# First full version of a batched graph-attention layer: five hand-synchronised engine programs with split-fp16 matmuls, a three-bank PSUM ring and next-batch work overlapped with the current batch

A Trainium2 kernel in raw Bass, reviewed for correctness before it was run.

## The reference

~~~python
import numpy as np
import jax
import jax.numpy as jnp
def _softmax(x, axis=-1):
    return jax.nn.softmax(x, axis=axis)
def _gelu(x):
    return jax.nn.gelu(x, approximate=True)
def _silu(x):
    return jax.nn.silu(x)
def _sigmoid(x):
    return jax.nn.sigmoid(x)
def _layernorm(x, axis=-1, eps=1e-05):
    m = jnp.mean(x, axis=axis, keepdims=True)
    v = jnp.var(x, axis=axis, keepdims=True)
    return (x - m) / jnp.sqrt(v + eps)
def _scatter_add(tgt, idx, src, axis=0):
    return tgt.at[idx].add(src)
def _segment_sum(src, seg, n):
    return jax.ops.segment_sum(src, seg, n)
kernel_name = 'mk_adj_preln_d1_adj_r2_c011bf'
def setup_inputs(seed: int=0):
    np.random.seed(seed)
    _w = jnp.asarray
    def _rec_inputs():
        import jax
        import jax.numpy as jnp
        _gk = jax.random.key(seed)
        x = 7.22e-05 + 1 * jax.random.normal(jax.random.fold_in(_gk, 1), (8, 1024, 512), jnp.float32)
        _w = (1.0 + jnp.arange(1024, dtype=jnp.float32)) ** (-0.5)
        _w = _w / _w.mean()
        _pij = jnp.clip(0.00390625 * _w[:, None] * _w[None, :], 0.0, 1.0)
        _a = jax.random.uniform(jax.random.fold_in(_gk, 2), (1024, 1024)) < _pij
        _a = jnp.logical_or(_a, jnp.eye(1024, dtype=bool))
        _af = _a.astype(jnp.float32)
        adj = _af
        return (x, adj)
    x, adj = _rec_inputs()
    def _L0_gnn_setup():
        import jax, jax.numpy as jnp
        import numpy as np
        EPS = 1e-08
        def _row_stochastic_causal(A, causal_mask):
            A = A * causal_mask
            deg = jnp.maximum(A.sum(axis=-1, keepdims=True), EPS)
            return A / deg
        key = jax.random.key(seed)
        k = jax.random.split(key, 5)
        B, N, D = (4, 1024, 512)
        s = 1.0 / np.sqrt(D)
        h = jax.random.normal(k[0], (B, N, D), dtype=jnp.float32)
        W_lang = jax.random.normal(k[1], (D, D), dtype=jnp.float32) * s
        W_grav = jax.random.normal(k[2], (D, D), dtype=jnp.float32) * s
        W_V = jax.random.normal(k[3], (D, D), dtype=jnp.float32) * s
        W_O = jax.random.normal(k[4], (D, D), dtype=jnp.float32) * s
        causal_mask = jnp.tril(jnp.ones((N, N), dtype=jnp.float32))
        gate_logit = jnp.zeros((), jnp.float32)
        log_sigma = jnp.zeros((), jnp.float32)
        return {'h': h, 'causal_mask': causal_mask, 'W_lang': W_lang, 'W_grav': W_grav, 'W_V': W_V, 'W_O': W_O, 'gate_logit': gate_logit, 'log_sigma': log_sigma}
    _L0_gnn_all = _L0_gnn_setup()
    _L0_gnn_in = {k: v for k, v in _L0_gnn_all.items() if k in ('W_lang', 'W_grav', 'W_V', 'W_O', 'gate_logit', 'log_sigma')}
    del _L0_gnn_all
    return {'x': x, 'adj': adj, 'L0_gnn_W_lang': _L0_gnn_in['W_lang'], 'L0_gnn_W_grav': _L0_gnn_in['W_grav'], 'L0_gnn_W_V': _L0_gnn_in['W_V'], 'L0_gnn_W_O': _L0_gnn_in['W_O'], 'L0_gnn_gate_logit': _L0_gnn_in['gate_logit'], 'L0_gnn_log_sigma': _L0_gnn_in['log_sigma']}
def reference(x, adj, L0_gnn_W_lang, L0_gnn_W_grav, L0_gnn_W_V, L0_gnn_W_O, L0_gnn_gate_logit, L0_gnn_log_sigma):
    import jax
    import jax.numpy as jnp
    def _L0_gnn_ref(h, causal_mask, W_lang, W_grav, W_V, W_O, gate_logit, log_sigma):
        import jax, jax.numpy as jnp
        import numpy as np
        EPS = 1e-08
        def _row_stochastic_causal(A, causal_mask):
            A = A * causal_mask
            deg = jnp.maximum(A.sum(axis=-1, keepdims=True), EPS)
            return A / deg
        z_l = jnp.einsum('bnd,ed->bne', h, W_lang)
        z_g = jnp.einsum('bnd,ed->bne', h, W_grav)
        v = jnp.einsum('bnd,ed->bne', h, W_V)
        N = h.shape[-2]
        not_eye = 1.0 - jnp.eye(N, dtype=h.dtype)
        zn = z_l / jnp.maximum(jnp.linalg.norm(z_l, axis=-1, keepdims=True), EPS)
        A_l = jnp.maximum(jnp.einsum('bnd,bmd->bnm', zn, zn), 0.0) * not_eye
        sq = jnp.sum(z_g * z_g, axis=-1, keepdims=True)
        d2 = jnp.maximum(sq + jnp.swapaxes(sq, -1, -2) - 2.0 * jnp.einsum('bnd,bmd->bnm', z_g, z_g), 0.0)
        sigma = jnp.exp(log_sigma)
        A_g = jnp.exp(-d2 / (2.0 * sigma * sigma)) * not_eye
        K_l = _row_stochastic_causal(A_l, causal_mask)
        K_g = _row_stochastic_causal(A_g, causal_mask)
        w_l = jax.nn.sigmoid(gate_logit)
        K = w_l * K_l + (1.0 - w_l) * K_g
        out = jnp.einsum('bnm,bmd->bnd', K, v)
        return jnp.einsum('bnd,ed->bne', out, W_O)
    h = jnp.maximum(_layernorm(x, axis=-1), 0.0)
    x = x + _L0_gnn_ref(h, adj, L0_gnn_W_lang, L0_gnn_W_grav, L0_gnn_W_V, L0_gnn_W_O, L0_gnn_gate_logit, L0_gnn_log_sigma)
    return x
_drawn_inputs = setup_inputs
def setup_inputs(seed=0):
    import zlib
    import numpy as np
    out = dict(_drawn_inputs(seed))
    spreads = {}
    factors = {}
    for name, (base, spread) in spreads.items():
        noise = np.random.default_rng([zlib.crc32(name.encode()), seed]).standard_normal(out[name].shape)
        drawn = base * np.exp(spread * noise) if base else spread * noise
        out[name] = jnp.asarray(drawn.astype(out[name].dtype))
    for name, factor in factors.items():
        out[name] = (out[name] * factor).astype(out[name].dtype)
    return out
~~~

## The kernel

A first version; none has passed the check yet.

The kernel computes the layer norm, both Gram matrices, the masked row-stochastic mix and the output projection for eight batches, with all semaphores written by hand. W_O and W_V are folded into one matrix. Each fp32 operand of the large products is held as a high and a low fp16 part and multiplied in three passes. Only the upper triangle of each symmetric Gram matrix is computed, and the lower blocks come from transposes. While batch b is being computed, the h and z tiles of batch b+1 pass through the same three ring banks.

~~~python
from contextlib import ExitStack
import numpy as np
import concourse.bass as bass
from concourse import mybir
F32 = mybir.dt.float32
F16 = mybir.dt.float16
I32 = mybir.dt.int32
ALU = mybir.AluOpType
ACT = mybir.ActivationFunctionType
AX = mybir.AxisListType
P = 128
BANK = 512
H_SCALE = 2.0
W_SCALE = 16.0
K_SCALE = 1024.0
LN_EPS = 1e-5
EPS = 1e-8
HI, LO = 0, 1
L, G = 0, 1
PASSES = ((HI, HI), (HI, LO), (LO, HI))
def gnn_kernel(nc, x, adj, w_lang, w_grav, w_v, w_o, gate_logit, log_sigma, out):
    B, N, D = x.shape
    T = N // P
    KC = D // P
    HALF = N // BANK
    HB = BANK // P
    ZT = 2 * KC * HALF
    ROW_AT = [sum(T - r for r in range(i)) for i in range(T + 1)]
    off_pieces = []
    for i in range(T - 1):
        for m in (L, G):
            j = i + 1
            while j < T:
                n = min(HB, T - j)
                off_pieces.append((m, i, j, n))
                j += n
    OFF = len(off_pieces)
    def ends_row(k):
        return k == OFF - 1 or off_pieces[k + 1][1] != off_pieces[k][1]
    raw_pieces = []
    for i in range(1, T):
        for m in (L, G):
            for j in range(0, i, HB):
                raw_pieces.append((m, i, j, min(HB, i - j)))
    RAW = len(raw_pieces)
    DG = 2 * T // HB
    RW = 2 * HALF
    def order(last):
        seq = [("diag", k) for k in range(DG)] + [("v", k) for k in range(T)] + [("row", k) for k in range(RW)]
        for k in range(OFF):
            seq.append(("off", k))
            if not last and k % 2 == 1 and k // 2 < T:
                seq.append(("h", k // 2))
        if not last:
            seq += [("z", k) for k in range(ZT)]
        return seq
    PM = 3
    assert len(order(False)) % PM == 0 and (T + ZT) % PM == 0
    with ExitStack() as ctx:
        def sb(name, shape, dt=F32):
            return ctx.enter_context(nc.sbuf_tensor(name, shape, dt))
        def sem(name):
            return ctx.enter_context(nc.semaphore(name))
        bank = [ctx.enter_context(nc.psum_tensor(f"bank{i}", [P, BANK], F32)) for i in range(8)]
        ring_bank, raw_bank, kt_bank, kv_bank = bank[0:3], bank[3:5], bank[5:7], bank[7]
        ident = sb("ident", [P, P])
        ones = sb("ones", [P, P])
        W = [sb(f"W{i}", [P, 2, KC, D], F16) for i in range(3)]
        adjm = sb("adjm", [P, T, N])
        hT = sb("hT", [P, 2, KC, N], F16)
        zT = [sb(f"zT{m}", [P, 2, KC, N], F16) for m in (L, G)]
        v = sb("v", [P, 2, T, D], F16)
        tri = sb("tri", [P, 2, ROW_AT[T] * P])
        masked = sb("masked", [P, 2, 2, N])
        KT = sb("KT", [P, 2, 2, T, P], F16)
        rows = sb("rows", [P, 2, N])
        xl = sb("xl", [P, 2, D])
        xr = sb("xr", [P, 4, D])
        stats = sb("stats", [P, 2, 6])
        mv = sb("mv", [P, 2, 2])
        ln = sb("ln", [P, 2, 4])
        half_neg = sb("half_neg", [P, 1])
        ln_eps = sb("ln_eps", [P, 1])
        h_scale = sb("h_scale", [P, 1])
        h_scale_neg = sb("h_scale_neg", [P, 1])
        half_pos = sb("half_pos", [P, T])
        sq = sb("sq", [P, 2, T])
        nrm = sb("nrm", [P, T])
        col = sb("col", [P, 2, T])
        spare = sb("spare", [P, 1])
        part = sb("part", [P, T, 2, 3])
        deg = sb("deg", [P, 2, 2])
        wr = sb("wr", [P, 2, 2])
        wmax = sb("wmax", [P, 3])
        wall = sb("wall", [P, 3])
        wpow = sb("wpow", [P, 3])
        winv = sb("winv", [P, 3])
        wsc = sb("wsc", [P, 3])
        wun = sb("wun", [P, 3])
        gs = sb("gs", [P, 2])
        gexp = sb("gexp", [P, 2])
        gtmp = sb("gtmp", [P, 4])
        wk = sb("wk", [P, 2])
        beta = sb("beta", [P, 1])
        vun = sb("vun", [P, 1])
        w_raw = [tri[:, L, i * KC * D:(i + 1) * KC * D].rearrange("p (c d) -> p c d", c=KC) for i in range(2)] + \
                [tri[:, G, i * KC * D:(i + 1) * KC * D].rearrange("p (c d) -> p c d", c=KC) for i in range(2)]
        woT = masked[:, L, :, :].rearrange("p a n -> p (a n)").rearrange("p (c d) -> p c d", c=KC)
        wvo = masked[:, G, :, :].rearrange("p a n -> p (a n)").rearrange("p (c d) -> p c d", c=KC)
        w_loaded = [sem(f"w_loaded{i}") for i in range(4)]
        adj_loaded, gs_loaded = sem("adj_loaded"), sem("gs_loaded")
        consts_ready, ident_ready, adj_ready = sem("consts_ready"), sem("ident_ready"), sem("adj_ready")
        wmax_ready, wall_ready, wscale_ready = sem("wmax_ready"), sem("wall_ready"), sem("wscale_ready")
        wt_full, wt_hi, wt_lo = sem("wt_full"), sem("wt_hi"), sem("wt_lo")
        woT_ready, wvo_full, wvo_ready = sem("woT_ready"), sem("wvo_full"), sem("wvo_ready")
        gexp_ready, scal_ready = sem("gexp_ready"), sem("scal_ready")
        xl_loaded = [sem(f"xl_loaded{i}") for i in range(2)]
        xr_loaded = [sem(f"xr_loaded{i}") for i in range(4)]
        stored = [sem(f"stored{i}") for i in range(4)]
        stats_ready, ln_ready, h_ready = sem("stats_ready"), sem("ln_ready"), sem("h_ready")
        full = {k: sem(f"{k}_full") for k in ("diag", "v", "row", "off", "h", "z")}
        hi_ready = {k: sem(f"{k}_hi") for k in ("v", "h", "z")}
        lo_ready = {k: sem(f"{k}_lo") for k in ("v", "h", "z")}
        diag_copied, row_copied, off_done = sem("diag_copied"), sem("row_copied"), sem("off_done")
        sq_ready, nrm_ready, rowdiag_ready = sem("sq_ready"), sem("nrm_ready"), sem("rowdiag_ready")
        corner_done, exp_ready = sem("corner_done"), sem("exp_ready")
        raw_full, raw_masked = sem("raw_full"), sem("raw_masked")
        wr_ready, lscaled, k_ready = sem("wr_ready"), sem("lscaled"), sem("k_ready")
        kt_full, kt_hi, kt_lo = sem("kt_full"), sem("kt_hi"), sem("kt_lo")
        kv_full, out_ready = sem("kv_full"), sem("out_ready")
        pool_step, vec_step = sem("pool_step"), sem("vec_step")
        COUNT = {"diag": DG, "v": T, "row": RW, "off": OFF, "h": T, "z": ZT}
        FREED = {"diag": diag_copied, "v": lo_ready["v"], "row": row_copied, "off": off_done,
                 "h": lo_ready["h"], "z": lo_ready["z"]}
        def nth(per_batch, b, i):
            return b * per_batch + (i + 1)
        def batch_of(kind, b):
            return b + 1 if kind in ("h", "z") else b
        def ring(last):
            seq = order(last)
            where = {}
            for g, piece in enumerate(seq):
                before = seq[g - PM] + (0,) if g >= PM else ("z", ZT - PM + g, -1)
                where[piece] = (ring_bank[g % PM], before)
            return where
        RING = {last: ring(last) for last in (False, True)}
        first = [("h", k) for k in range(T)] + [("z", k) for k in range(ZT)]
        FIRST = {p: (ring_bank[g % PM], first[g - PM] + (-1,) if g >= PM else None) for g, p in enumerate(first)}
        def tri_at(m, i, j, n):
            at = (ROW_AT[i] + j - i) * P
            return tri[:, m, at:at + n * P]
        def z_tile(k):
            return k // (KC * HALF), k // HALF % KC, k % HALF
        def split_target(kind, k, p):
            if kind == "v":
                return v[:, p, k, :]
            if kind == "h":
                return hT[:, p, :, k * P:(k + 1) * P]
            m, e, hf = z_tile(k)
            return zT[m][:, p, e, hf * BANK:(hf + 1) * BANK]
        def split_source(kind, bank_):
            return bank_[:, :].rearrange("p (k n) -> p k n", k=KC) if kind == "h" else bank_[:, :]
        block = ctx.enter_context(nc.Block())
        @block.sync
        def _(sp):
            def load_xl(b, i):
                sp.dma_start(xl[:, i % 2, :], x[b, i * P:(i + 1) * P, :]).then_inc(xl_loaded[i % 2], 16)
            def load_xr(b, i):
                sp.dma_start(xr[:, i % 4, :], x[b, i * P:(i + 1) * P, :]).then_inc(xr_loaded[i % 4], 16)
            def store(b, i):
                sp.wait_ge(out_ready, nth(T, b, i))
                sp.dma_start(out[b, i * P:(i + 1) * P, :], xr[:, i % 4, :]).then_inc(stored[i % 4], 16)
            sources = (w_lang, w_grav, w_o, w_v)
            sp.dma_start(w_raw[0], sources[0].rearrange("(c p) d -> p c d", p=P)).then_inc(w_loaded[0], 16)
            load_xl(0, 0)
            load_xl(0, 1)
            for i in range(1, 4):
                sp.dma_start(w_raw[i], sources[i].rearrange("(c p) d -> p c d", p=P)).then_inc(w_loaded[i], 16)
            sp.dma_start(gs[:, 0:1], bass.AP(gate_logit.tensor, 0, [[0, P], [1, 1]])).then_inc(gs_loaded, 16)
            sp.dma_start(gs[:, 1:2], bass.AP(log_sigma.tensor, 0, [[0, P], [1, 1]])).then_inc(gs_loaded, 16)
            sp.dma_start(adjm[:, :, :], adj.rearrange("(t p) m -> p t m", p=P)).then_inc(adj_loaded, 16)
            for i in range(2, T):
                sp.wait_ge(full["h"], i - 1)
                load_xl(0, i)
            for i in range(4):
                load_xr(0, i)
            def batch(b, last):
                if not last:
                    for i in range(T):
                        sp.wait_ge(full["h"], nth(T, b, T + i - 2))
                        load_xl(b + 1, i)
                for i in range(T):
                    store(b, i)
                    if i + 4 < T or not last:
                        sp.wait_ge(stored[i % 4], 16 * nth(T // 4, b, i // 4))
                        if i + 4 < T:
                            load_xr(b, i + 4)
                        else:
                            load_xr(b + 1, i + 4 - T)
            with sp.Fori(0, B - 1) as b:
                batch(b, False)
            batch(B - 1, True)
            for j in range(4):
                sp.wait_ge(stored[j], 16 * B * T // 4)
        @block.gpsimd
        def _(pool):
            nc.gpsimd.memset(ones[:, :], 1.0)
            nc.gpsimd.memset(half_neg[:, :], -0.5)
            nc.gpsimd.memset(half_pos[:, :], 0.5)
            nc.gpsimd.memset(ln_eps[:, :], LN_EPS)
            nc.gpsimd.memset(h_scale[:, :], H_SCALE)
            nc.gpsimd.memset(h_scale_neg[:, :], -H_SCALE)
            nc.gpsimd.memset(ident[:, :], 0.0).then_inc(consts_ready, 1)
            pool.wait_ge(consts_ready, 1)
            nc.gpsimd.affine_select(out=ident[:, :], in_=ident[:, :], compare_op=ALU.not_equal, fill=1.0, base=0,
                                    pattern=[[-1, P]], channel_multiplier=1).then_inc(ident_ready, 1)
            steps = [0]
            def step(ins):
                steps[0] += 1
                ins.then_inc(pool_step, 1)
                return steps[0]
            def layernorm(b, i):
                s = ln[:, i % 2, :]
                pool.wait_ge(stats_ready, nth(T, b, i))
                k = step(nc.gpsimd.tensor_tensor(s[:, 0:1], mv[:, i % 2, 1:2], ln_eps[:, :], ALU.add))
                pool.wait_ge(pool_step, base(b) + k)
                k = step(nc.gpsimd.tensor_tensor(s[:, 0:1], s[:, 0:1], half_neg[:, :], ALU.pow))
                pool.wait_ge(pool_step, base(b) + k)
                nc.gpsimd.tensor_tensor(s[:, 1:2], s[:, 0:1], h_scale[:, :], ALU.mult)
                k = step(nc.gpsimd.tensor_tensor(s[:, 2:3], s[:, 0:1], h_scale_neg[:, :], ALU.mult))
                pool.wait_ge(pool_step, base(b) + k)
                nc.gpsimd.tensor_tensor(s[:, 3:4], mv[:, i % 2, 0:1], s[:, 2:3], ALU.mult).then_inc(ln_ready, 1)
            def base(b):
                return b * (3 * T)
            for i in range(T):
                layernorm(0, i)
                if i == 1:
                    for w in range(3):
                        pool.wait_ge(wmax_ready, w + 1)
                        nc.gpsimd.partition_all_reduce(wall[:, w:w + 1], wmax[:, w:w + 1], P,
                                                       bass.bass_isa.ReduceOp.max).then_inc(wall_ready, 1)
            pool.wait_ge(adj_loaded, 16)
            for i in range(T):
                d = adjm[:, i, i * P:(i + 1) * P]
                nc.gpsimd.affine_select(out=d, in_=d, compare_op=ALU.not_equal, fill=0.0, base=0,
                                        pattern=[[-1, P]], channel_multiplier=1).then_inc(adj_ready, 1)
            def batch(b, last):
                pool.wait_ge(sq_ready, nth(1, b, 0))
                nc.gpsimd.tensor_tensor(nrm[:, :], sq[:, L, :], half_pos[:, :], ALU.pow).then_inc(nrm_ready, 1)
                if not last:
                    steps[0] = 0
                    for i in range(T):
                        layernorm(b + 1, i)
            with pool.Fori(0, B - 1) as b:
                batch(b, False)
            batch(B - 1, True)
        @block.scalar
        def _(act):
            def high(kind, b, k, where):
                act.wait_ge(full[kind], nth(COUNT[kind], b, k))
                nc.scalar.activation(split_target(kind, k, HI), split_source(kind, where), ACT.Copy).then_inc(hi_ready[kind], 1)
            def make_h(b, i):
                act.wait_ge(ln_ready, nth(T, b, i))
                nc.scalar.activation(xl[:, i % 2, :], xl[:, i % 2, :], ACT.Relu, bias=ln[:, i % 2, 3:4],
                                     scale=ln[:, i % 2, 1:2]).then_inc(h_ready, 1)
            act.wait_ge(gs_loaded, 32)
            nc.scalar.activation(gexp[:, 0:1], gs[:, 0:1], ACT.Exp, scale=-1.0)
            nc.scalar.activation(gexp[:, 1:2], gs[:, 1:2], ACT.Exp).then_inc(gexp_ready, 1)
            for w in range(2):
                act.wait_ge(wscale_ready, w + 1)
                for k in range(KC):
                    act.wait_ge(wt_full, w * KC + k + 1)
                    nc.scalar.activation(W[w][:, HI, k, :], bank[w * KC + k][:, :], ACT.Copy,
                                         scale=wsc[:, w:w + 1]).then_inc(wt_hi, 1)
            for k in range(KC):
                act.wait_ge(wt_full, 2 * KC + k + 1)
                nc.scalar.activation(woT[:, k, :], bank[k][:, :], ACT.Copy).then_inc(woT_ready, 1)
            for k in range(KC):
                act.wait_ge(wvo_full, k + 1)
                nc.scalar.activation(wvo[:, k, :], bank[KC + k][:, :], ACT.Copy).then_inc(wvo_ready, 1)
            make_h(0, 0)
            make_h(0, 1)
            for i in range(T):
                high("h", 0, i, FIRST["h", i][0])
                if i + 2 < T:
                    make_h(0, i + 2)
            act.wait_ge(wscale_ready, 3)
            for k in range(KC):
                nc.scalar.activation(W[2][:, HI, k, :], wvo[:, k, :], ACT.Copy, scale=wsc[:, 2:3]).then_inc(wt_hi, 1)
            for k in range(ZT):
                high("z", 0, k, FIRST["z", k][0])
            def batch(b, last):
                where = RING[last]
                for k in range(DG):
                    act.wait_ge(full["diag"], nth(DG, b, k))
                    m, i0 = k * HB // T, k * HB % T
                    for i in range(HB):
                        ins = nc.scalar.activation(tri_at(m, i0 + i, i0 + i, 1), where["diag", k][0][:, i * P:(i + 1) * P], ACT.Copy)
                    ins.then_inc(diag_copied, 1)
                for k in range(T):
                    high("v", b, k, where["v", k][0])
                for k in range(RW):
                    act.wait_ge(full["row"], nth(RW, b, k))
                    m, hf = k // HALF, k % HALF
                    nc.scalar.activation(rows[:, m, hf * BANK:(hf + 1) * BANK], where["row", k][0][:, :], ACT.Copy).then_inc(row_copied, 1)
                if not last:
                    make_h(b + 1, 0)
                    make_h(b + 1, 1)
                for kind, k in order(last):
                    if kind == "h":
                        high("h", b + 1, k, where["h", k][0])
                        if k + 2 < T:
                            make_h(b + 1, k + 2)
                    if kind == "off" and ends_row(k):
                        exp_row(b, off_pieces[k][1])
                exp_row(b, T - 1)
                for s in range(-1, T):
                    if s >= 0:
                        if not last:
                            high("z", b + 1, 2 * s, where["z", 2 * s][0])
                        for hf in range(HALF):
                            act.wait_ge(kt_full, nth(T * HALF, b, s * HALF + hf))
                            nc.scalar.activation(KT[:, s % 2, HI, hf * HB:(hf + 1) * HB, :],
                                                 kt_bank[hf][:, :].rearrange("p (j n) -> p j n", j=HB), ACT.Copy).then_inc(kt_hi, 1)
                    if s + 1 < T:
                        act.wait_ge(wr_ready, nth(T, b, s + 1))
                        r = (s + 1) % 2
                        nc.scalar.activation(masked[:, L, r, :], masked[:, L, r, :], ACT.Copy, scale=wr[:, r, L:L + 1]).then_inc(lscaled, 1)
                    if s >= 0 and not last:
                        high("z", b + 1, 2 * s + 1, where["z", 2 * s + 1][0])
            def exp_row(b, i):
                if i < T - 1:
                    act.wait_ge(off_done, nth(OFF, b, max(k for k in range(OFF) if off_pieces[k][1] == i)))
                else:
                    act.wait_ge(corner_done, nth(1, b, 0))
                t = tri_at(G, i, i, T - i)
                nc.scalar.activation(t, t, ACT.Exp, scale=beta[:, 0:1]).then_inc(exp_ready, 1)
            act.wait_ge(scal_ready, 1)
            with act.Fori(0, B - 1) as b:
                batch(b, False)
            batch(B - 1, True)
        @block.vector
        def _(dve):
            steps = [0, 0]
            def link(ins, b=None):
                steps[1 if b is not None else 0] += 1
                ins.then_inc(vec_step, 1)
                if b is None:
                    dve.wait_ge(vec_step, steps[0])
                else:
                    dve.wait_ge(vec_step, b * LINKS + (steps[0] + steps[1]))
            def low(kind, b, k, where):
                dve.wait_ge(hi_ready[kind], nth(COUNT[kind], b, k))
                nc.vector.tensor_tensor(split_target(kind, k, LO), split_source(kind, where), split_target(kind, k, HI),
                                        ALU.subtract).then_inc(lo_ready[kind], 1)
            def statistics(b, i, now=None):
                dve.wait_ge(xl_loaded[i % 2], 16 * nth(T // 2, b, i // 2))
                link(nc.vector.bn_stats(stats[:, i % 2, :], xl[:, i % 2, :]), now)
                nc.vector.memset(spare[:, :], 0.0)
                nc.vector.bn_aggr(mv[:, i % 2, :], stats[:, i % 2, :]).then_inc(stats_ready, 1)
            def scale_of(w):
                dve.wait_ge(wall_ready, w + 1)
                c = slice(w, w + 1)
                link(nc.vector.tensor_scalar_max(wpow[:, c], wall[:, c], 1e-30))
                link(nc.vector.tensor_single_scalar(wpow[:, c].bitcast(I32), wpow[:, c].bitcast(I32), 0x7F800000, ALU.bitwise_and))
                link(nc.vector.tensor_scalar(winv[:, c].bitcast(I32), wpow[:, c].bitcast(I32), -1.0, float(0x7F000000), ALU.mult, ALU.add))
                nc.vector.tensor_scalar_mul(wun[:, c], wpow[:, c], 1.0 / (W_SCALE * H_SCALE))
                nc.vector.tensor_scalar_mul(wsc[:, c], winv[:, c], W_SCALE).then_inc(wscale_ready, 1)
            def low_weights(w, k, src):
                dve.wait_ge(wt_hi, w * KC + k + 1)
                nc.vector.scalar_tensor_tensor(W[w][:, LO, k, :], src, wsc[:, w:w + 1], W[w][:, HI, k, :], ALU.mult, ALU.subtract).then_inc(wt_lo, 1)
            def largest(w, src):
                nc.vector.tensor_reduce(wmax[:, w:w + 1], src, AX.XY, ALU.max, apply_absolute_value=True).then_inc(wmax_ready, 1)
            for w in range(2):
                dve.wait_ge(w_loaded[w], 16)
                largest(w, w_raw[w])
                statistics(0, w)
            for w in range(2):
                scale_of(w)
                dve.wait_ge(wscale_ready, w + 1)
                for k in range(KC):
                    low_weights(w, k, bank[w * KC + k][:, :])
            dve.wait_ge(wvo_ready, KC)
            largest(2, wvo)
            for i in range(T):
                low("h", 0, i, FIRST["h", i][0])
                if i + 2 < T:
                    statistics(0, i + 2)
            scale_of(2)
            dve.wait_ge(wscale_ready, 3)
            for k in range(KC):
                low_weights(2, k, wvo[:, k, :])
            dve.wait_ge(gexp_ready, 1)
            link(nc.vector.tensor_scalar_add(gtmp[:, 0:1], gexp[:, 0:1], 1.0))
            link(nc.vector.reciprocal(gtmp[:, 1:2], gtmp[:, 0:1]))
            link(nc.vector.tensor_scalar_mul(wk[:, L:L + 1], gtmp[:, 1:2], K_SCALE))
            link(nc.vector.tensor_scalar(wk[:, G:G + 1], wk[:, L:L + 1], -1.0, K_SCALE, ALU.mult, ALU.add))
            link(nc.vector.tensor_tensor(gtmp[:, 2:3], gexp[:, 1:2], gexp[:, 1:2], ALU.mult))
            link(nc.vector.reciprocal(gtmp[:, 3:4], gtmp[:, 2:3]))
            link(nc.vector.tensor_scalar(beta[:, :], gtmp[:, 3:4], wun[:, G:G + 1], wun[:, G:G + 1], ALU.mult, ALU.mult))
            nc.vector.tensor_scalar_mul(vun[:, :], wun[:, 2:3], 1.0 / K_SCALE).then_inc(scal_ready, 1)
            for k in range(ZT):
                low("z", 0, k, FIRST["z", k][0])
            dve.wait_ge(adj_ready, T)
            dve.wait_ge(scal_ready, 1)
            link(nc.vector.memset(part[:, :, :, :], 0.0))
            def mask(b, i):
                r = i % 2
                for m, scalar, op in ((L, 0.0, ALU.max), (G, 1.0, ALU.min)):
                    for piece, (pm, pi, j, n) in enumerate(raw_pieces):
                        if (pm, pi) == (m, i):
                            dve.wait_ge(raw_full, nth(RAW, b, piece))
                            nc.vector.scalar_tensor_tensor(masked[:, m, r, j * P:(j + n) * P], raw_bank[piece % 2][:, 0:n * P], scalar,
                                                           adjm[:, i, j * P:(j + n) * P], op, ALU.mult,
                                                           accum_out=part[:, i, m, j // HB:j // HB + 1]).then_inc(raw_masked, 1)
                    if m == G:
                        dve.wait_ge(exp_ready, nth(T, b, i))
                    ins = nc.vector.scalar_tensor_tensor(masked[:, m, r, i * P:N], tri_at(m, i, i, T - i), scalar,
                                                         adjm[:, i, i * P:N], op, ALU.mult, accum_out=part[:, i, m, 2:3])
                link(ins, b)
                link(nc.vector.reduce_sum(deg[:, r, :], part[:, i, :, :], AX.X), b)
                link(nc.vector.tensor_scalar_max(deg[:, r, :], deg[:, r, :], EPS), b)
                link(nc.vector.reciprocal(deg[:, r, :], deg[:, r, :]), b)
                nc.vector.tensor_tensor(wr[:, r, :], deg[:, r, :], wk[:, :], ALU.mult).then_inc(wr_ready, 1)
            def combine(b, i):
                r = i % 2
                dve.wait_ge(lscaled, nth(T, b, i))
                nc.vector.scalar_tensor_tensor(masked[:, G, r, :], masked[:, G, r, :], wr[:, r, G:G + 1], masked[:, L, r, :],
                                               ALU.mult, ALU.add).then_inc(k_ready, 1)
            def batch(b, last):
                where = RING[last]
                steps[1] = 0
                for m in (L, G):
                    for i in range(T):
                        if i % HB == 0:
                            dve.wait_ge(diag_copied, nth(DG, b, (m * T + i) // HB))
                        ins = nc.vector.scalar_tensor_tensor(masked[:, m, 0, i * P:(i + 1) * P], tri_at(m, i, i, 1), 1.0, ident[:, :], ALU.mult, ALU.mult,
                                                             accum_out=sq[:, m, i:i + 1])
                    if m == L:
                        ins.then_inc(sq_ready, 1)
                low("v", b, 0, where["v", 0][0])
                dve.wait_ge(nrm_ready, nth(1, b, 0))
                link(nc.vector.tensor_scalar(nrm[:, :], nrm[:, :], wun[:, L:L + 1], EPS, ALU.mult, ALU.max), b)
                link(nc.vector.reciprocal(nrm[:, :], nrm[:, :]), b)
                nc.vector.tensor_scalar(col[:, L, :], nrm[:, :], wun[:, L:L + 1], None, ALU.mult)
                link(nc.vector.tensor_scalar_mul(col[:, G, :], sq[:, G, :], 0.5), b)
                low("v", b, 1, where["v", 1][0])
                for m in (L, G):
                    for i in range(T):
                        ins = nc.vector.tensor_scalar(rows[:, m, i * P:(i + 1) * P], ident[:, :], col[:, m, i:i + 1], None, ALU.mult)
                    ins.then_inc(rowdiag_ready, 1)
                    low("v", b, 2 + m, where["v", 2 + m][0])
                for k in range(4, T):
                    low("v", b, k, where["v", k][0])
                if not last:
                    statistics(b + 1, 0, b)
                    statistics(b + 1, 1, b)
                dve.wait_ge(row_copied, nth(RW, b, RW - 1))
                def finish(m, i, j, n, src):
                    op = ALU.mult if m == L else ALU.subtract
                    return nc.vector.scalar_tensor_tensor(tri_at(m, i, j, n), src, col[:, m, i:i + 1], rows[:, m, j * P:(j + n) * P], op, op)
                for kind, k in order(last):
                    if kind == "off":
                        m, i, j, n = off_pieces[k]
                        if j == i + 1:
                            finish(m, i, i, 1, tri_at(m, i, i, 1))
                        dve.wait_ge(full["off"], nth(OFF, b, k))
                        ins = finish(m, i, j, n, where["off", k][0][:, 0:n * P])
                        ins.then_inc(off_done, 1)
                    if kind == "h":
                        low("h", b + 1, k, where["h", k][0])
                        if k + 2 < T:
                            statistics(b + 1, k + 2, b)
                finish(L, T - 1, T - 1, 1, tri_at(L, T - 1, T - 1, 1))
                finish(G, T - 1, T - 1, 1, tri_at(G, T - 1, T - 1, 1)).then_inc(corner_done, 1)
                dve.wait_ge(corner_done, nth(1, b, 0))
                mask(b, 0)
                combine(b, 0)
                for s in range(T + 1):
                    if s + 1 < T:
                        mask(b, s + 1)
                    if s < T:
                        if not last:
                            low("z", b + 1, 2 * s, where["z", 2 * s][0])
                        for hf in range(HALF):
                            dve.wait_ge(kt_hi, nth(T * HALF, b, s * HALF + hf))
                            nc.vector.tensor_tensor(KT[:, s % 2, LO, hf * HB:(hf + 1) * HB, :],
                                                    kt_bank[hf][:, :].rearrange("p (j n) -> p j n", j=HB),
                                                    KT[:, s % 2, HI, hf * HB:(hf + 1) * HB, :], ALU.subtract).then_inc(kt_lo, 1)
                    if s + 1 < T:
                        combine(b, s + 1)
                    if s < T and not last:
                        low("z", b + 1, 2 * s + 1, where["z", 2 * s + 1][0])
                    if s > 0:
                        i = s - 1
                        dve.wait_ge(kv_full, nth(T, b, i))
                        dve.wait_ge(xr_loaded[i % 4], 16 * nth(T // 4, b, i // 4))
                        nc.vector.scalar_tensor_tensor(xr[:, i % 4, :], kv_bank[:, :], vun[:, 0:1], xr[:, i % 4, :],
                                                       ALU.mult, ALU.add).then_inc(out_ready, 1)
            LINKS = T + 3 + 4 * T
            with dve.Fori(0, B - 1) as b:
                batch(b, False)
            assert steps[1] == LINKS
            batch(B - 1, True)
        @block.tensor
        def _(pe):
            def transpose(dst, src):
                return nc.tensor.transpose(dst, src, ident[:, :])
            def free_of(before, b):
                kind, k, back = before
                pe.wait_ge(FREED[kind], nth(COUNT[kind], batch_of(kind, b) + back, k))
            def product(dst, pairs):
                n = len(pairs) * len(PASSES)
                at = 0
                for lhs, rhs in pairs:
                    for pl, pr in PASSES:
                        last = nc.tensor.matmul(dst, lhs(pl), rhs(pr), start=at == 0, stop=at == n - 1)
                        at += 1
                return last
            def h_piece(b, k, where):
                pe.wait_ge(h_ready, nth(T, b, k))
                for c in range(KC):
                    last = transpose(where[:, c * P:(c + 1) * P], xl[:, k % 2, c * P:(c + 1) * P])
                last.then_inc(full["h"], 1)
            def z_piece(b, k, where):
                m, e, hf = z_tile(k)
                last = product(where[:, :], [(lambda p, c=c: W[m][:, p, c, e * P:(e + 1) * P],
                                              lambda p, c=c: hT[:, p, c, hf * BANK:(hf + 1) * BANK]) for c in range(KC)])
                last.then_inc(full["z"], 1)
            def v_piece(b, k, where):
                last = product(where[:, :], [(lambda p, c=c: hT[:, p, c, k * P:(k + 1) * P],
                                              lambda p, c=c: W[2][:, p, c, :]) for c in range(KC)])
                last.then_inc(full["v"], 1)
            def gram(m, i, j, n, dst):
                return product(dst, [(lambda p, c=c: zT[m][:, p, c, i * P:(i + 1) * P],
                                      lambda p, c=c: zT[m][:, p, c, j * P:(j + n) * P]) for c in range(KC)])
            pe.wait_ge(ident_ready, 1)
            for w in range(3):
                pe.wait_ge(w_loaded[w], 16)
                for k in range(KC):
                    if w == 2:
                        pe.wait_ge(wt_lo, k + 1)
                    for c in range(KC):
                        last = transpose(bank[(w % 2) * KC + k][:, c * P:(c + 1) * P], w_raw[w][:, c, k * P:(k + 1) * P])
                    last.then_inc(wt_full, 1)
            pe.wait_ge(w_loaded[3], 16)
            pe.wait_ge(woT_ready, KC)
            for k in range(KC):
                pe.wait_ge(wt_lo, KC + k + 1)
                for f in range(KC):
                    last = nc.tensor.matmul(bank[KC + k][:, :], w_raw[3][:, f, k * P:(k + 1) * P], woT[:, f, :],
                                            start=f == 0, stop=f == KC - 1)
                last.then_inc(wvo_full, 1)
            for k in range(T):
                where, before = FIRST["h", k]
                if before:
                    free_of(before, 0)
                h_piece(0, k, where)
            pe.wait_ge(lo_ready["h"], T)
            for k in range(ZT):
                where, before = FIRST["z", k]
                free_of(before, 0)
                z_piece(0, k, where)
            pe.wait_ge(wvo_ready, KC)
            pe.wait_ge(wt_lo, 3 * KC)
            def batch(b, last_batch):
                where = RING[last_batch]
                def take(kind, k):
                    bank_, before = where[kind, k]
                    free_of(before, b)
                    return bank_
                pe.wait_ge(lo_ready["z"], nth(ZT, b, ZT - 1))
                for kind, k in order(last_batch):
                    if kind == "z":
                        break
                    bank_ = take(kind, k)
                    if kind == "diag":
                        m, i0 = k * HB // T, k * HB % T
                        for i in range(HB):
                            last = gram(m, i0 + i, i0 + i, 1, bank_[:, i * P:(i + 1) * P])
                        last.then_inc(full["diag"], 1)
                    if kind == "v":
                        v_piece(b, k, bank_)
                    if kind == "row":
                        m, hf = k // HALF, k % HALF
                        if hf == 0:
                            pe.wait_ge(rowdiag_ready, nth(2, b, m))
                        nc.tensor.matmul(bank_[:, :], ones[:, :], rows[:, m, hf * BANK:(hf + 1) * BANK], start=True,
                                         stop=True).then_inc(full["row"], 1)
                    if kind == "off":
                        m, i, j, n = off_pieces[k]
                        gram(m, i, j, n, bank_[:, 0:n * P]).then_inc(full["off"], 1)
                    if kind == "h":
                        h_piece(b + 1, k, bank_)
                def raws(m, i):
                    for piece, (pm, pi, j, n) in enumerate(raw_pieces):
                        if (pm, pi) == (m, i):
                            if piece >= 2:
                                pe.wait_ge(raw_masked, nth(RAW, b, piece - 2))
                            if m == L and piece == 0:
                                pe.wait_ge(off_done, nth(OFF, b, OFF - 1))
                            if m == G:
                                pe.wait_ge(exp_ready, nth(T, b, j + n - 1))
                            for q in range(n):
                                last = transpose(raw_bank[piece % 2][:, q * P:(q + 1) * P], tri_at(m, j + q, i, 1))
                            last.then_inc(raw_full, 1)
                def z_next(k):
                    if not last_batch:
                        if k == 0:
                            pe.wait_ge(lo_ready["h"], nth(T, b + 1, T - 1))
                        z_piece(b + 1, k, take("z", k))
                def aggregate(i):
                    if i > 0:
                        pe.wait_ge(out_ready, nth(T, b, i - 1))
                    else:
                        pe.wait_ge(lo_ready["v"], nth(T, b, T - 1))
                    at = 0
                    for j in range(T):
                        if j % HB == 0:
                            pe.wait_ge(kt_lo, nth(T * HALF, b, i * HALF + j // HB))
                        for pl, pr in PASSES:
                            last = nc.tensor.matmul(kv_bank[:, :], KT[:, i % 2, pl, j, :], v[:, pr, j, :], start=at == 0,
                                                    stop=at == T * len(PASSES) - 1)
                            at += 1
                    last.then_inc(kv_full, 1)
                for s in range(T + 1):
                    if s + 1 < T:
                        raws(L, s + 1)
                    if s < T:
                        z_next(2 * s)
                    if s + 1 < T:
                        raws(G, s + 1)
                    if s < T:
                        pe.wait_ge(k_ready, nth(T, b, s))
                        for hf in range(HALF):
                            if s > 0:
                                pe.wait_ge(kt_lo, nth(T * HALF, b, (s - 1) * HALF + hf))
                            for q in range(HB):
                                j = hf * HB + q
                                last = transpose(kt_bank[hf][:, q * P:(q + 1) * P], masked[:, G, s % 2, j * P:(j + 1) * P])
                            last.then_inc(kt_full, 1)
                        z_next(2 * s + 1)
                    if s > 0:
                        aggregate(s - 1)
            with pe.Fori(0, B - 1) as b:
                batch(b, False)
            batch(B - 1, True)
_INS = ["x", "adj", "L0_gnn_W_lang", "L0_gnn_W_grav", "L0_gnn_W_V", "L0_gnn_W_O", "L0_gnn_gate_logit", "L0_gnn_log_sigma"]
def kernel(**inputs):
    import concourse.bacc as bacc
    from concourse.bass_utils import run_bass_kernel_spmd
    nc = bacc.Bacc("TRN2", target_bir_lowering=False, num_devices=1)
    arrays, args = {}, []
    for name in _INS:
        a = np.ascontiguousarray(inputs[name])
        if a.ndim == 0:
            a = a.reshape(1)
        arrays[f"in_{name}_dram"] = a
        args.append(nc.dram_tensor(f"in_{name}_dram", a.shape, mybir.dt.from_np(a.dtype), kind="ExternalInput").ap())
    x = inputs["x"]
    args.append(nc.dram_tensor("out_0_dram", x.shape, F32, kind="ExternalOutput").ap())
    gnn_kernel(nc, *args)
    r = run_bass_kernel_spmd(nc, [arrays], core_ids=[0])
    return r.results[0]["out_0_dram"]
~~~

## The check

The check is the build for the chip, then a run in the instruction-level simulator with its race detector on. The run must end, and the outputs must be finite and agree with the reference within bounds. The ways it can end:

A. it passes
B. a data race: two accesses to the same memory (SBUF, PSUM or DRAM) that nothing orders, a PSUM bank conflict among them
C. a semaphore race: a wait that different increments can meet, or an increment or clear that is not ordered with a wait and can change what the wait sees
D. deadlock or hang: instructions wait on each other for ever, whether the build finds the cycle, the simulator stops, or the run times out
E. NaN or inf turns up in an output or on the way
F. wrong values: finite, but they differ from the reference by more than the check allows
G. a read of memory that was never written or still holds another tile's data, or an access out of bounds
H. the build refuses the kernel: no space, an operand or instruction that the hardware rules do not allow, or a check of the builder such as low-precision accumulation
I. the chip stops the program with an error

## The review, before the run

Sizes: T=8, KC=4, HALF=2, ZT=16, OFF=20, RAW=20, DG=4, RW=4.

**PSUM ring.** A full batch has 4+8+4+20+8+16 = 60 pieces, and the prologue has 24. Both are multiples of 3, so the first pieces of a batch correctly wait on z13, z14 and z15. The `back` of -1 cancels the +1 of `batch_of`. Each kind is freed by its last reader: ACT for diag and row, DVE for off, and DVE's low half (itself after ACT's high half) for v, h and z. No bank has two engines on it at once.

**Other banks.**
- Raw pieces wait on `raw_masked` two pieces back. Pieces 0 and 1 are covered by the previous batch's last `k_ready`.
- `kt_bank` waits on the previous `kt_lo`. At s=0, `aggregate(7)` of the batch before has already waited for both halves.
- `kv_bank` at i=0 has no `out_ready` wait. `lo_ready["v"]` of this batch covers it, because DVE issues those subtracts after the last output of the previous batch.
- Prologue banks 3 to 7 are covered by `woT_ready`, `wvo_ready` and `wt_lo`.

**SBUF reuse.**
- `w_raw` lies in `tri`. ACT's first diag copy follows every PE read, and DVE's `largest` reads are ordered through `wscale_ready`.
- `woT` and `wvo` lie in `masked`. DVE waits for `wvo_ready` and the last `wt_hi` before its scratch writes.
- `hT` of b+1 is written after `full["h"]`, behind the v matmuls in PE order. `zT` and `v` follow the same pattern.
- `masked[:, G, r]` is rewritten by `mask(i+2)` only after DVE has waited for `kt_hi` of row i.
- `xl` is reloaded two h pieces later: `nth(T, b, T + i - 2)` gives 8b+7 for i=0, which is h piece 6.
- `xr` is reloaded only after `stored`. The final wait of 256 matches 16 stores of 16 per slot.

**Counts.** DVE links per batch are 3 + 8 + 32 = 43 = `LINKS`. Pool makes 3 steps per layernorm, so `base(b)` = 24b holds, with `steps` reset. DMA semaphores have one transfer in flight, except `gs_loaded`, whose wait of 32 needs both.

**Same-engine reads after writes.** DVE chains go through `link`. `sq[:, G, :]` and `col[:, L, :]` have no increment of their own, but a later linked instruction on the same in-order engine covers them. ACT reads its own `wvo` only after `wscale_ready` reaches 3, which depends on `wvo_ready`.

**Deadlock.** In the tail, PE's `raws(G, 5)` needs pieces 8 and 9 masked. DVE does that at the start of its own s=4, and everything it needs from s=3 precedes it on PE. z(2s) needs low z(2s-3), finished in loop s-2. ACT's `lscaled` for s+1 needs only `mask(s+1)`. SP's h waits come before its stores, and no h piece depends on those stores. No cycle was found.

**Initialisation.** `part` is cleared once, and its unused slots stay zero. All 36 blocks per matrix in `tri` are written before they are read.

**Numerics.** Scaled weights stay below 32, z and v reach about 1000, and K·1024 is at most 512, so fp16 holds them. `winv` uses multiples of 2^23, which are exact in fp32. Off-diagonal G exponents are near -170 and become 0, as in the reference. An empty row gives 0 × 5e10 = 0. `beta`, `vun` and the gate weights match the formulas.

**Space.** The large buffers take 205,824 bytes per partition and the small ones about 1 KiB. The Trainium skill's SBUF page gives about 208 KiB (212,992 bytes) usable, so they fit. PSUM uses all eight banks. The kernel needs about 65 semaphores, against the 256 on the core, of which some are reserved.

**Least trusted place.** The builder-facing forms deserve the least trust: `ALU.pow` in a Pool `tensor_tensor`, the integer immediate `0x7F800000`, `accum_out` on `scalar_tensor_tensor`, and register-valued waits inside `Fori`. Code reading cannot close these fully, but each use is consistent throughout the file.

Chances: A 67%, B 6%, C 3%, D 4%, E 2%, F 5%, G 2%, H 10%, I 1%.

Forecast: A

## The result

The version passed the check.

## Why

The version passed, so the waits, counts and numerics held in that run. No earlier try and no run with a part left out is shown. Every slip below is not run and follows only from the code.

**Ring banks.** A non-last batch has 60 pieces, the prologue 24, and both divide by `PM = 3`. The first three pieces of a batch therefore reuse the banks of z13, z14 and z15. `before = seq[g - PM] + (0,) if g >= PM else ("z", ZT - PM + g, -1)` names them. For the first, `free_of` waits for 16b + 14. Without the -1 it would wait for 16(b+1) + 14. PE makes those z tiles only later in its own program, so it would hang.

**Groups sharing a bank.** A diag piece puts four Gram blocks into one bank, each with its own `start=at == 0`. The Trainium skill's PSUM page says a starting matmul clears the written-bits of the whole bank over its quadrants, but not the data. `product` finishes all twelve matmuls of one block before the next block starts, so no open sum loses its bits. With the contraction loop outside the block loop, later matmuls would, on the chip, overwrite partial sums and give wrong values.

**Output bank.** `kv_bank` is single. For i > 0, `pe.wait_ge(out_ready, nth(T, b, i - 1))` orders the new sum after DVE's read of the old one. `kt_lo` cannot replace it: DVE issues row i's `kt_lo` before it reads the output of row i-1 in the same trip. For i = 0, both `lo_ready["v"]` and this batch's `kt_lo` come after the previous batch's last output.

**Input slots.** `sp.wait_ge(full["h"], nth(T, b, T + i - 2))` lets `xl[:, i % 2, :]` be reloaded only after PE has transposed the tile two places earlier. One piece less would let the DMA overwrite a tile still being read. Each slot has its own semaphore.

**Mix rows.** DVE waits for both halves of `kt_hi` for row i before `mask(b, i + 2)` rewrites the same slot of `masked`. PE has then finished transposing row i. `KT` has two slots. The transposes of row s follow `aggregate(s - 2)` on PE, so ACT's copy cannot overwrite a slot in use.

**Vector chain.** A non-last batch has 8 + 3 + 32 = 43 links, equal to `LINKS = T + 3 + 4 * T`. Too small a constant would let later trips pass their waits early, but `assert steps[1] == LINKS` would stop the build. The last batch has fewer links, and nothing follows it.

**Row sums.** `part` is cleared once. Used slots are rewritten each batch and unused ones stay zero. Had `accum_out` added to the old contents, later batches would carry old sums, and the check covers all eight.

**Numerics.** The fp16 pairs keep three of the four partial products. The weight and input scales are powers of two, and scaled z and v are estimated to reach about 1000, inside fp16. Rows with zero G weight give zero times a large finite factor.

**What is not settled.** One pass does not show how close the values came to the bounds, nor which waits are redundant.

## On a chip

The skill's VectorE page says integer operands are converted to fp32 and are exact only below 2^24, while `scale_of` does arithmetic on int32 bit patterns above 2^24, with the constant 0x7F000000. These patterns are multiples of 2^23 and should survive the conversion, but nothing shown runs them on a chip. Nothing shown measures the accuracy of `ALU.pow` on the Pool engine there either.

## The review in hindsight

The forecast was right. What decided it was counting each wait: the ring lengths 60 and 24 against three banks, `LINKS` at 43, the `xl` reload at 8b + 7, and the tail walked in the program order of each engine. The space sum of 205,824 bytes is also correct. The builder-facing forms it trusted least were accepted, and the largest single share of its doubt, H at 10%, had gone there.

There is one real gap. The review checks when PSUM banks are freed and that no two engines use one at once. It never looks at accumulation flags, although a diag piece opens four `start` groups in one bank. That can give wrong numbers without any race. The answer was in `product`: `last = nc.tensor.matmul(dst, lhs(pl), rhs(pr), start=at == 0, stop=at == n - 1)` runs a block to its end before the next begins.

A smaller gap is that it did not ask whether `accum_out` overwrites or adds to its destination, which matters because `part` is cleared only once for eight batches.

## What to carry to other kernels

When pieces of several kinds share a ring of banks across loop trips, check that the pieces per trip divide by the ring size, and work out the first waits of a trip with real numbers. When several accumulation groups share a PSUM bank, check that each one ends before the next starting matmul, because the PSUM page says that matmul clears the written-bits of the whole bank over its quadrants. For a single-buffered output bank, find the wait tied to its last reader. An earlier signal from the same reading engine does not cover it.
